# A change to a kernel

A Trainium2 kernel in raw Bass. Each change is traced through the code before it is run; then its result is given, and at the end why.

## The inputs

From the reference program:

~~~python
kernel_name = 'mk_decoder_preln_d1_seqx_r4_80fc40'
~~~

The reference program's inputs, by name, type and shape:

~~~text
x: float32 [8, 256, 512]
ctx_512: float32 [8, 256, 128]
L0_attn_Wq: float32 [512, 512]
L0_attn_Wkv: float32 [512, 256]
L0_attn_Wo: float32 [512, 512]
L0_attn_bo: float32 [512]
L0_ffn_gate_w: float32 [32, 512]
L0_ffn_gate_bias: float32 [32]
L0_ffn_w1: float32 [32, 512, 256]
L0_ffn_w2: float32 [32, 256, 512]
L0_ffn_w3: float32 [32, 512, 256]
L0_ffn_shared_gate: float32 [512, 512]
L0_ffn_shared_up: float32 [512, 512]
L0_ffn_shared_down: float32 [512, 512]
~~~

## The kernel

This version passes the check below. Parts that the changes do not touch are left out, as marked.

~~~python
import numpy as np
import concourse.bass as bass
from concourse import mybir
from contextlib import ExitStack
F32 = mybir.dt.float32
F32R = mybir.dt.float32r
BF16 = mybir.dt.bfloat16
U32 = mybir.dt.uint32
ALU = mybir.AluOpType
ACT = mybir.ActivationFunctionType
AX = mybir.AxisListType
P = 128
B, S, D = 8, 256, 512
N = B * S
NT = N // P
DC = D // P
H, KVH, HD = 16, 4, 32
# ... lines 18 to 20 left out
XH, XKV, XD = 32, 8, 16
XREP = XH // XKV
NE, TOPK, F, CAP = 32, 4, 256, 128
GRP = 4
EPG = NE // GRP
EPS = 1e-5
NEG = -1e30
# ... lines 28 to 35 stand in the diff
RING = 6
XRING = 3
PIECES = B * 6
# ... lines 39 to 78 left out
def build(nc, x, ctx, wq, wkv, wo, bo, gw, gb, w1, w2, w3, sg, su, sd,
          c_masks, c_mats, c_qrows, c_krows, c_small, c_token, c_slots, out):
    st = ExitStack()
    def sb(name, shape, dt=F32):
        return st.enter_context(nc.sbuf_tensor(name, shape, dt))
# ... lines 84 to 89 left out
    with st:
# ... lines 91 to 98 left out
        ones = sb("ones", [P, P])
# ... lines 100 to 103 left out
        token = sb("token", [P, NT], U32)
        gb_s = sb("gb_s", [P, NE])
# ... lines 106 to 112 stand in the diff
        def place(cols, dt=F32):
            a = arena[:, top[0]:top[0] + cols]
            top[0] += cols
            assert top[0] <= ARENA, top[0]
            if dt is not F32:
                a = a.bitcast(dt)
            return a
# ... lines 120 to 125 left out
        ctx_s = place(2 * P)
# ... lines 127 to 129 left out
        fetch_at = top[0]
# ... lines 131 to 136 left out
        qf = place(DC * SQ).rearrange("p (c n) -> p c n", c=DC)
        qh = place(DC * SQ, dt=F32R).rearrange("p (c n) -> p c n", c=DC)
        ql = place(DC * SQ, dt=F32R).rearrange("p (c n) -> p c n", c=DC)
# ... lines 140 to 151 stand in the diff
        e4 = [arena[:, a:a + 512] for a in (xt_at, xt_at + 512, xr_at, xr_at + 512)]
        tmp, junk_at = place(D), top[0]
        junk = place(D)
        sg_at = top[0]
# ... lines 156 to 158 left out
        ht_at = top[0]
        ht_sh = place(DC * S).rearrange("p (c n) -> p c n", c=DC)
        th_sh = place(S)
# ... lines 162 to 168 stand in the diff
        shift = {n: sb(f"shift{n}", [P, 2]) for n in (1, 3)}
        power = sb("power", [P, 2])
# ... lines 171 to 175 left out
        sc = sb("sc", [P, 2, NE])
# ... lines 177 to 180 left out
        eq = sb("eq", [P, 2, GRP, GRP])
        sel = sb("sel", [P, 2, GRP])
        v8 = sb("v8", [P, 2, 8])
# ... lines 184 to 190 stand in the diff
        sck, posk, drop, slot, wgt = (sb(n, [P, 2, TOPK]) for n in ("sck", "posk", "drop", "slot", "wgt"))
        tot = sb("tot", [P, 2])
        slot_u = sb("slot_u", [P, 2 * TOPK], U32)
        sdat = sb("sdat", [P, 2 * TOPK, 2], U32)
        def view(src, at_, cols):
# ... lines 196 to 205 stand in the diff
        th_e = [view(arena, junk_at + r * F, F) for r in range(2)]
        he = [view(arena, ht_at + DC * S + r * F, F) for r in range(2)]
        hte = [view(arena, ht_at + r * 2 * P, 2 * P).rearrange("p (c n) -> p c n", c=2) for r in range(2)]
        ye = ([view(arena, ox_at + r * D, D) for r in range(4)] + [view(res, (2 * 4 + r) * D, D) for r in range(2)])
        fetched = ([view(arena, fetch_at + r * D, D) for r in range(3)]
                   + [view(res, (2 * 2 + r) * D, D) for r in range(4)] + [view(arena, ht_at + 4 * P, D)]
                   + [view(res, (2 * slot_ + t) * D, D) for slot_ in (5, 0, 1) for t in range(2)])
        assert len(fetched) == FETCH and len(ye) == YR and 4 * D <= xr_at - ox_at and fetch_at + 3 * D <= xn3_at
        iw = sb("iw", [P, NE * 2], U32)
        id_f = sb("id_f", [P, PAIRED])
        twice = sb("twice", [P, 1])
        once_f = sb("once_f", [P, 1])
        once = sb("once", [P, PAIRED // 2], U32)
        f32r = qs[:].rearrange("p h n -> p (h n)")
        ones_r = view(f32r, 0, P)
        id_diag = view(f32r, P, P)
        same = view(f32r, 2 * P, P)
        y_hi, y_lo = (view(f32r, 3 * P + r * D, D) for r in range(2))
        w2_hi = view(f32r, 3 * P + 2 * D, 2 * D).rearrange("p (c n) -> p c n", c=2)
# ... lines 225 to 228 left out
        pt, qa, qx, va, vb = ps("pt", 1024), ps("qa", 1024), ps("qx", 1024), ps("va", 512), ps("vb", 512)
        abank = [qa[:, 0:512], qa[:, 512:1024]]
        xbank = [qx[:, 0:512], qx[:, 512:1024]]
        quad = abank + xbank
        duo = [qa, qx]
        piece_bank = [pt[:, 512:1024], abank[0], pt[:, 512:1024], va[:, :]]
        xo_bank = [va[:, :], va[:, :], pt[:, :]]
        names = """mats_in const_in ident_ready const_moved const_ready clear x_in x1_in wkv_in wq_in w_in shared_in ctx_in
# ... lines 237 to 243 stand in the diff
            sh_gu sh_th sh_free sh_sig sh_ga sh_h sh_down sh_added
            id_diag id_t same y_hi y_split twice_t pair_ready w2_hi w2_split ht_hi xe_t xe_tr up_done th_done ga_done h_done ht_t ht_ready down_done y_ready""".split()
        s = {n: sem(n) for n in names}
        final_out = [sem(f"final_out{b}") for b in range(B)]
        late_in = {b: sem(f"x{b}_in") for b in range(RING, B)}
        wg_in = [sem(f"wg_in{r}") for r in range(EU)]
# ... lines 250 to 252 left out
        def tile(b, t, n=1):
            at_ = b % RING * (2 * D) + t * D
            return res[:, at_:at_ + n * D]
# ... lines 256 to 260 left out
        def wait_evicted(engine, i):
            if i < POOLED:
                engine.wait_ge(s["sh_free"], i + 1)
            elif piece(i)[1]:
                engine.wait_ge(s["sh_h"], hiddens_before(i) + 1)
            else:
                engine.wait_ge(s["sh_added"], downs_before(i) + 1)
        def pieces_ending(k, v):
            at_ = v - (16 if k == 2 else 0)
# ... lines 270 to 283 left out
        def hold(engine, semaphore, count):
            if isinstance(count, int):
                engine.wait_ge(semaphore, count)
                return
            if engine.engine not in wait_register:
                wait_register[engine.engine] = engine.alloc_register("wait_count")
            engine.reg_mov(wait_register[engine.engine], count)
            engine.wait_ge(s["const_ready"], 1)
            engine.wait_ge(semaphore, wait_register[engine.engine])
        AT_QUERY = (-1, -1, -1, 1)
        AT_CONTEXT, AT_THIRD, AT_LOGITS, AT_TANH = 7, (11, 13), (20, 21), 22
# ... lines 295 to 299 left out
        LEAD = 5
        AT_OUT, AT_NORM, AT_FIRST = 20, 26, 25
# ... lines 302 to 315 stand in the diff
                sp.dma_start(dst, src).then_inc(s[signal], 16)
            rows = x.rearrange("b (u p) d -> p (b u) d", p=P)
# ... lines 318 to 320 left out
            def gate_or_up_in(e, a):
                sp.dma_start(h13[e % EU][:, a], (w1, w3)[a][e].rearrange("(c p) f -> p c f", c=DC)
                             ).then_inc(wg_in[e % EU], 16)
            def down_in(e):
                sp.dma_start(h2[e % EU], w2[e].rearrange("(c p) d -> p c d", c=2)).then_inc(wg_in[e % EU], 16)
            def expert_in(e):
                for a in range(2):
                    gate_or_up_in(e, a)
                down_in(e)
# ... lines 330 to 341 left out
            def later_loads():
# ... lines 343 to 348 left out
                sp.wait_ge(s["const_moved"], 1)
# ... lines 350 to 352 left out
            def _(k, a, x, g, n):
# ... lines 354 to 369 left out
                if a:
# ... lines 371 to 378 stand in the diff
                if k == B:
                    sp.wait_ge(s["n_t"], B)
                    sp.wait_ge(s["vx_ready"], B)
                    sp.wait_ge(s["kxs_in"], B * 96)
                    sp.wait_ge(s["qxs1_in"], B * 96)
                    sp.wait_ge(s["qxs2_in"], B * 96)
                    sp.wait_ge(s["st_unit"], B * AU)
# ... lines 386 to 395 stand in the diff
                    hold(sp, s["m_rows"], k + 1)
                    go(qs[100:101].bitcast(F32), nmh[:].bitcast(F32), "shift_in")
# ... lines 398 to 402 left out
                if a:
                    if x:
# ... lines 405 to 423 stand in the diff
                    sp.wait_ge(s["up_done"], e - EU + 1)
                    gate_or_up_in(e, 0)
                if e > EU:
                    sp.wait_ge(s["down_done"], e - EU)
                    down_in(e - 1)
                    sp.wait_ge(s["y_ready"], e - EU)
# ... lines 430 to 432 left out
        def _(pool):
# ... lines 434 to 445 left out
            nc.gpsimd.memset(vx, 1.0).then_inc(s["const_ready"], 1)
            pool.wait_ge(s["const_ready"], 1)
# ... lines 448 to 456 stand in the diff
                pool.wait_ge(s["sh_free"], i + 1)
                if up:
# ... lines 459 to 461 left out
                    nc.gpsimd.tensor_tensor(th_sh, th_sh, gate_sh, ALU.mult).then_inc(s["sh_ga"], 1)
# ... lines 463 to 465 left out
                    nc.gpsimd.tensor_tensor(ht_sh[:, m, :], th_sh, up_sh, ALU.mult).then_inc(s["sh_h"], 1)
# ... lines 467 to 474 left out
            def _(k, a, x, g, n):
# ... lines 476 to 495 left out
                if a and x:
# ... lines 497 to 505 stand in the diff
                        tokens_to_slots(k - 1, AT_SLOTS.index(v))
# ... lines 507 to 517 left out
            pool.wait_ge(s["sc_out"], B * 2 * TOPK * 16)
            pool.wait_ge(s["xnd_out"], B * 16)
            pool.wait_ge(s["ks_in"], B * 96)
            pool.wait_ge(s["x2"], B * 3)
            pool.wait_ge(s["slot_ready"], B)
# ... lines 523 to 532 left out
            pool.wait_ge(s["wo_done"], B * 2)
# ... lines 534 to 539 left out
            pool.wait_ge(s["sh_down"], B * 2)
# ... lines 541 to 559 left out
            for landed in pair_out:
                pool.wait_ge(landed, PAIRED // 2 * 16)
        @block.scalar
        def _(act):
            def copy(dst, src, signal, func=ACT.Copy, **kw):
                nc.scalar.activation(dst, src, func, **kw).then_inc(s[signal], 1)
# ... lines 566 to 618 left out
            def _(k, a, x, g, n):
# ... lines 620 to 634 left out
                def third_out(t):
                    act.wait_ge(s["t3_t"], 2 * k - 3 + t)
                    if k - 2 >= XRING:
                        act.wait_ge(s["sh_gu"], (k - 1 - XRING) * DC)
                    copy(xt3[:, (k - 2) % XRING, :, t * P:t * P + P],
                         pt[:, 0:512].rearrange("p (c n) -> p c n", c=DC), "xt3_ready")
                for v in range(XU):
                    if a and v == AT_CONTEXT - 3:
                        act.wait_ge(s["v_t"], k + 1)
                        copy(vs, va[:, 0:3 * P].rearrange("p (s n) -> p s n", s=3), "v_ready")
# ... lines 645 to 653 stand in the diff
                        third_out(AT_THIRD.index(v))
# ... lines 655 to 666 left out
                def cross(v):
                    act.wait_ge(s["xst_unit"], k * XU - XU + v + 1)
# ... lines 669 to 673 left out
                def pair_out(pair):
                    act.wait_ge(s["xpv_done"], k * XW - XW + pair * 4 + 4)
# ... lines 676 to 712 left out
                    tokens_out()
# ... lines 714 to 725 stand in the diff
                    act.wait_ge(s["up_done"], e - 1)
                copy(xgt[e % 2], pt[:, 0:D].rearrange("p (c n) -> p c n", c=DC), "xe_tr")
            for i in range(POOLED + 10, PIECES):
                shared_tanh(i)
            act.wait_ge(s["t3_t"], B * 2)
            act.wait_ge(s["xnd_out"], B * 16)
            act.wait_ge(s["x2"], B * 3)
            expert_tokens(0)
            for e in range(NE):
# ... lines 735 to 742 left out
                act.wait_ge(wg_in[e % EU], e // EU * 48 + 48)
# ... lines 744 to 747 left out
        def _(dve):
            v_ = nc.vector
            chain = {"base": 0, "n": 0}
            def link(ins):
                chain["n"] += 1
                ins.then_inc(s["dve"], 1)
                hold(dve, s["dve"], chain["base"] + chain["n"])
            def norm_tile(n, b, t):
                return v_.bn_stats(stats[n][0][:, t, :], tile(b, t))
            def norm_stats(n):
                bnst, mv, _ = stats[n]
# ... lines 759 to 764 left out
            def norm_apply(n, b, dst):
# ... lines 766 to 773 stand in the diff
                dve.wait_ge(s["abs_sum"], b * 3 + 3)
# ... lines 775 to 795 left out
            def choose_experts():
# ... lines 797 to 806 left out
                link(v_.tensor_tensor(oh[:], iota.unsqueeze(1).unsqueeze(1).broadcast_to([P, 2, TOPK, NE]),
                                      idf[:].unsqueeze(3).broadcast_to([P, 2, TOPK, NE]), ALU.is_equal))
# ... lines 809 to 816 stand in the diff
                link(v_.scalar_tensor_tensor(wgt[:], sck[:], 2.0, tot[:].unsqueeze(2).broadcast_to([P, 2, TOPK]),
                                             ALU.mult, ALU.mult))
            def take_slots(k):
                dve.wait_ge(s["pos_t"], k - 1)
                hold(dve, s["sc_out"], k * (2 * TOPK * 16) - 4 * TOPK * 16)
                count = xbank[0]
# ... lines 823 to 830 stand in the diff
                v_.tensor_copy(sdat[:, :, 1].bitcast(F32), wgt[:].rearrange("p t k -> p (t k)"))
# ... lines 832 to 856 left out
            def _(k, a, x, g, n):
                chain.update(base=chain["base"] + chain["n"], n=0)
                if a:
                    dve.wait_ge(s["vt_ready"], k + 1)
                    v_.tensor_tensor(kl, va[:, 0:S], kh.bitcast(F32), ALU.subtract).then_inc(s["k_split"], 1)
                def queries():
                    dve.wait_ge(s["q_t"], k + 1)
                    dve.wait_ge(s["cwb_ready"], k + 1)
                    v_.tensor_tensor(qf, qa[:].rearrange("p (c n) -> p c n", c=DC)[:, :, 0:SQ],
                                     cwb[:, GLOB:S].unsqueeze(1).broadcast_to([P, DC, SQ]), ALU.mult
# ... lines 867 to 873 stand in the diff
                    v_.reduce_max(mx[:, blk * H + q * 4:blk * H + q * 4 + 4],
                                  abank[1 - u % 2].rearrange("p (h n) -> p h n", h=4), AX.X).then_inc(s["s_max"], 1)
                def self_rows():
# ... lines 877 to 883 left out
                    v_.tensor_tensor(nml[:], nmx[:], nmh[:].bitcast(F32), ALU.subtract).then_inc(s["m_rows"], 1)
                def choice_free():
                    dve.wait_ge(s["th_ready"], k - 1)
                    hold(dve, s["pos_t"], k - 2)
                def cross_rows(half):
# ... lines 889 to 902 stand in the diff
                            if v == AT_QUERY[3] + 1:
# ... lines 904 to 918 left out
                else:
                    if a:
                        queries()
# ... lines 922 to 929 stand in the diff
                        for u in range(AU):
# ... lines 931 to 945 left out
                if a:
# ... lines 947 to 965 left out
                    for t in range(2):
                        dve.wait_ge(s["wo_done"], k * 2 + t + 1)
# ... lines 968 to 974 left out
                def cross_out(w):
                    tiles, half = (1, 0) if w < 2 else (2, 1)
                    dve.wait_ge(s["xo_t"], k * 3 - 3 + w + 1)
                    o = xo_bank[w].rearrange("p (h c) -> p h c", c=2 * XD)
                    heads = tiles * (XH // 2)
# ... lines 980 to 990 left out
                if a:
# ... lines 992 to 1002 stand in the diff
                    cross_out(2)
# ... lines 1004 to 1014 left out
            def split_down(e):
# ... lines 1016 to 1018 left out
                v_.tensor_tensor(w2_lo, h2[e % EU], w2_hi.bitcast(F32), ALU.subtract).then_inc(s["w2_split"], 1)
                dve.wait_ge(s["ht_hi"], e + 1)
                v_.tensor_tensor(ht_lo, va[:, 0:2 * P].rearrange("p (c n) -> p c n", c=2), ht_hi.bitcast(F32),
                                 ALU.subtract).then_inc(s["ht_ready"], 1)
# ... lines 1023 to 1026 left out
            def same_tokens(i):
# ... lines 1028 to 1033 left out
                v_.tensor_copy(once[:, i:i + 1], once_f[:]).then_inc(s["same"], 1)
            def split_second(i):
# ... lines 1036 to 1040 left out
                v_.tensor_tensor(y_lo, y, y_hi.bitcast(F32), ALU.subtract).then_inc(s["y_split"], 1)
            def join_pair(i):
                dve.wait_ge(s["twice_t"], i + 1)
                dst = ye[2 * i % YR]
                v_.tensor_tensor(dst, dst, xbank[1], ALU.add).then_inc(s["pair_ready"], 1)
# ... lines 1046 to 1051 left out
            for e in range(NE):
# ... lines 1053 to 1058 left out
                v_.scalar_tensor_tensor(he[e % 2], th_e[e % 2], 0.5, abank[e % 2][:, F:2 * F], ALU.mult,
                                        ALU.mult).then_inc(s["h_done"], 1)
# ... lines 1061 to 1075 left out
        def _(pe):
            mm, tr = nc.tensor.matmul, nc.tensor.transpose
            def transpose_norm(src, dst, signal, tiles=(0, 1)):
# ... lines 1079 to 1082 left out
                if 1 in tiles:
                    op.then_inc(s[signal], 1)
# ... lines 1085 to 1091 left out
            def shared_step(i, c):
# ... lines 1093 to 1103 left out
                if up:
                    w, part = ((sg_s, 0), (su_s, 1))[c // DC]
# ... lines 1106 to 1131 left out
            def _(k, a, x, g, n):
# ... lines 1133 to 1187 left out
                def context():
# ... lines 1189 to 1192 left out
                    op.then_inc(s["c_t"], 1)
                def self_scores(u):
# ... lines 1195 to 1202 left out
                    rows = SPLIT_ROWS + ALIBI_ROWS
# ... lines 1204 to 1210 left out
                def self_maxima():
                    pe.wait_ge(s["s_max"], k * AU + AU)
                    tr(pt[0:H, 0:P], mx[:, 0:H], ident[:])
                    tr(pt[0:H, 256:256 + P], mx[:, H:2 * H], ident[:]).then_inc(s["m_t"], 1)
                def cross_maxima(half):
                    pe.wait_ge(s["x_max"], k * XU - XU + half * 16 + 16)
# ... lines 1217 to 1226 left out
                def shared_slot(n_):
                    at_ = n_ - (16 if k == 2 else 0)
                    if k not in FIRST_PIECE or at_ < 0:
                        return
# ... lines 1231 to 1237 stand in the diff
                if x:
                    if a:
# ... lines 1240 to 1242 left out
                    if g and not (isinstance(k, int) and k == 2):
                        pe.wait_ge(s["slot_ready"], k - 2)
# ... lines 1245 to 1260 stand in the diff
                                    queries(ch)
                            if v == AT_CONTEXT - 3:
# ... lines 1263 to 1298 left out
                if a and not x:
                    keep_busy(4)
                    for u in range(AU):
                        self_scores(u)
# ... lines 1303 to 1331 stand in the diff
                        pe.wait_ge(s["e_ready"], k * AU + u - 1)
                    rows = SPLIT_ROWS + ALIBI_ROWS + SHIFT_ROWS
# ... lines 1334 to 1336 left out
                def weigh(q):
# ... lines 1338 to 1344 left out
                    for kind in range(6):
                        for h in range(4):
                            o = va[h * HD:h * HD + HD]
                            kw = dict(start=kind == 0, stop=kind == 5, skip_group_check=True,
                                      tile_position=(0, h * HD))
# ... lines 1350 to 1362 left out
                def project(t):
# ... lines 1364 to 1366 left out
                    op.then_inc(s["wo_done"], 1)
                def cross_back(w):
                    half = w // 2
                    pe.wait_ge(s["ox_ready"], k * 4 - 4 + 2 * half + 2)
                    if w == 1:
                        pe.wait_ge(s["x2"], k * 3 - 3 + w)
                    for i, t in enumerate((w,) if w < 2 else (0, 1)):
                        for m in range(4):
                            at_, kv = i * 512 + m * P, half * 4 + m
                            op = tr(xo_bank[w][:, at_:at_ + P], ox[:, kv * S + t * P:kv * S + t * P + P], ident[:])
                    op.then_inc(s["xo_t"], 1)
                if x:
                    if k == 1:
                        pe.wait_ge(s["clear"], 4)
                    pe.wait_ge(s["xshift1_in"], k * 32)
                    pe.wait_ge(s["vx_ready"], k)
# ... lines 1383 to 1390 stand in the diff
                    if not a:
                        shared_piece(POOLED)
                for j in range(AU):
# ... lines 1394 to 1400 stand in the diff
                    if a and j % 2 == 0 and j >= 2:
# ... lines 1402 to 1443 left out
                if g:
# ... lines 1445 to 1448 left out
                    mm(count[:, 2 * NE:3 * NE], onesb[:], chosen[:, 0:NE], start=False, stop=False,
                       skip_group_check=True)
                    mm(count[:, 2 * NE:3 * NE], onesb[:], chosen[:, NE:2 * NE], start=False, stop=True,
                       skip_group_check=True).then_inc(s["pos_t"], 1)
                if n:
# ... lines 1454 to 1460 stand in the diff
                    if not a:
                        shared_piece(POOLED + 1)
            def bring(e):
# ... lines 1464 to 1466 left out
                rows = fetched[e % FETCH].rearrange("p (c n) -> p c n", c=DC)
# ... lines 1468 to 1470 left out
            def spread_ids(i):
                pe.wait_ge(s["id_diag"], i + 1)
                pe.wait_ge(s["same"], i)
                mm(vb[:, 0:P], ones_r, id_diag, start=True, stop=True).then_inc(s["id_t"], 1)
            def shared_tokens(i):
# ... lines 1476 to 1479 left out
                mm(xbank[1], same, y_lo, start=False, stop=True).then_inc(s["twice_t"], 1)
# ... lines 1481 to 1492 left out
            pe.wait_ge(s["sh_added"], B * 2)
            bring(0)
            for e in range(NE):
                pe.wait_ge(wg_in[e % EU], e // EU * 48 + 48)
# ... lines 1497 to 1518 left out
_INS = ["x", "ctx_512", "L0_attn_Wq", "L0_attn_Wkv", "L0_attn_Wo", "L0_attn_bo", "L0_ffn_gate_w", "L0_ffn_gate_bias",
        "L0_ffn_w1", "L0_ffn_w2", "L0_ffn_w3", "L0_ffn_shared_gate", "L0_ffn_shared_up", "L0_ffn_shared_down"]
def kernel(**inputs):
# ... lines 1522 to 1527 left out
    given = {n: _np.asarray(inputs[n]) for n in _INS}
    given["L0_ffn_gate_w"] = given["L0_ffn_gate_w"].T
    wq = given["L0_attn_Wq"].reshape(D, H // DC, DC, HD)
    given["L0_attn_Wq"] = wq.transpose(0, 2, 3, 1).reshape(D, D)
# ... lines 1532 to 1538 stand in the diff
        arrays[f"in_{name}"] = a
# ... lines 1540 to 1544 left out
~~~

## The check

Each version is built for the chip and then run in the instruction-level simulator with its race detector on. The run must end, and the outputs must be finite and agree with the reference within bounds. A version can fail by a data race, a semaphore race, a deadlock, NaN or inf, wrong values, a read of memory that it has not written, or a refusal by the build. The simulator fills memory that was never written with NaN and refuses most reads of bytes that still belong to an earlier tile. The race detector takes semaphore waits and drains, with what follows from them, as order. Queue order serves between TensorE's matmuls and transposes, except in the row-tile case below; on another engine it does not order a compute instruction's write after an earlier compute instruction's read, whatever the distance. It also counts as data races, when nothing orders them, two engines on one PSUM bank and 32-partition quadrant, reads included; two matmuls from different row tiles of one tiling mode into one bank and quadrant; and two Pool instructions in which different Q7 cores both read or both write the same 16 partitions, the cores being counted from each operand's start partition. A wait on an engine's compute instruction covers its earlier compute instructions. Most reads of SBUF or PSUM bytes last written under another tensor's name are refused, padding included.

## Change 1, to the kernel above

~~~diff
--- before.py
+++ after.py
@@ -28,8 +28,10 @@
 SPLIT_ROWS = 3 * HD
 ALIBI_ROWS = 4
 SHIFT_ROWS = 2
-XSPLIT_ROWS = 6 * XD
-EU = 10
+XSPLIT_ROWS = 3 * XD
+XROWS = XSPLIT_ROWS + SHIFT_ROWS
+SIDE = 64
+EU = 8
 FETCH = 14
 YR = 6
 PAIRED = NE
@@ -106,7 +108,9 @@
         bo_s = sb("bo_s", [P, D])
         qs = sb("qs", [P, H, SQ], F32R)
         ks = sb("ks", [P, 2, KVH, P], F32R)
-        ARENA = 35328
+        qxs = sb("qxs", [P, XH // 2, S], F32R)
+        kxs = [sb(f"kxs{r}", [P, XKV // 2, S], F32R) for r in range(2)]
+        ARENA = 29568
         arena = sb("arena", [P, ARENA + XRING * DC * S])
         xt3 = arena[:, ARENA:].rearrange("p (b c n) -> p b c n", b=XRING, c=DC)
         top = [0]
@@ -140,12 +144,9 @@
         ox = arena[:, ox_at:ox_at + XKV * S]
         xr_at = top[0]
         xr = place(DC * S)
-        xp = [place(DC * S // 2, dt=BF16) for _ in range(3)]
-        kr = place(S)
-        kp = [place(S // 2, dt=BF16) for _ in range(3)]
-        qxs_at = top[0]
-        qxs = place(XH * S // 2, dt=BF16).rearrange("p (h n) -> p h n", h=XH)
-        kxs = [place(XKV * S // 2, dt=BF16).rearrange("p (h n) -> p h n", h=XKV) for _ in range(2)]
+        xp = [place(DC * S, dt=F32R) for _ in range(2)]
+        kp = [place(S, dt=F32R) for _ in range(2)]
+        vx_at = top[0]
         vx = place(2 * XKV * 2 * XD).rearrange("p (t h c) -> p t h c", t=2, h=XKV)
         ex_at = top[0]
         ex = [place(512) for _ in range(4)]
@@ -162,7 +163,8 @@
         gate_sh, up_sh = place(S), place(S)
         down_sh = arena[:, top[0] - 2 * S:top[0]]
         assert top[0] == ARENA, top[0]
-        nxh, nxl = ([sb(f"{n}{h}", [XH // 2, S], BF16) for h in range(2)] for n in ("nxh", "nxl"))
+        nxh, nxl = ([half_rows[h * 32:h * 32 + XH // 2] for h in range(2)]
+                    for half_rows in (sb("nxh", [SIDE, S], F32R), sb("nxl", [SIDE, S], F32R)))
         nmx = sb("nmx", [H, SQ])
         nmh, nml = sb("nmh", [H, SQ], F32R), sb("nml", [H, SQ], F32R)
         stats = {n: (sb(f"bnst{n}", [P, 2, 6]), sb(f"mv{n}", [P, 2, 2]), sb(f"rstd{n}", [P, 2])) for n in (1, 2, 3)}
@@ -184,7 +186,7 @@
         i8 = sb("i8", [P, 2, 8], U32)
         idf = sb("idf", [P, 2, TOPK])
         oh = sb("oh", [P, 2, TOPK, NE])
-        ohs = sb("ohs", [P, 2, TOPK, NE])
+        ohs = tmp[:, 0:2 * TOPK * NE].rearrange("p (t k e) -> p t k e", t=2, k=TOPK)
         chosen = sb("chosen", [P, 2 * NE], BF16)
         seen = sb("seen", [P, NE])
         pos = sb("pos", [P, 2, NE])
@@ -196,10 +198,10 @@
             return src[:, at_:at_ + cols]
         WCOLS = 3 * DC * F
         homes = ([(arena, r * WCOLS) for r in range(3)] + [(arena, xr_at)]
-                 + [(arena, qxs_at + r * WCOLS) for r in range(3)] + [(arena, sg_at + r * WCOLS) for r in range(2)]
+                 + [(arena, vx_at)] + [(arena, sg_at + r * WCOLS) for r in range(2)]
                  + [(arena, ARENA)])
-        assert len(homes) == EU and WCOLS <= XRING * DC * S and 3 * WCOLS <= fetch_at and xr_at + WCOLS <= qxs_at
-        assert qxs_at + 3 * WCOLS <= junk_at and sg_at + 2 * WCOLS <= ht_at
+        assert len(homes) == EU and WCOLS <= XRING * DC * S and 3 * WCOLS <= fetch_at and xr_at + WCOLS <= vx_at
+        assert vx_at + WCOLS <= junk_at and sg_at + 2 * WCOLS <= ht_at
         h13 = [view(src, at_, 2 * DC * F).rearrange("p (a c f) -> p a c f", a=2, c=DC) for src, at_ in homes]
         h2 = [view(src, at_ + 2 * DC * F, 2 * D).rearrange("p (c n) -> p c n", c=2) for src, at_ in homes]
         xgt = [view(arena, xn3_at + r * D, D).rearrange("p (c n) -> p c n", c=DC) for r in range(2)]
@@ -237,7 +239,7 @@
             ln1_stats ln2_stats ln3_stats ln1_rstd ln2_rstd ln3_rstd ln1_shift ln3_shift xn1 xn2 xn3 abs_sum diag x_t xt_ready cw_t
             cwb_ready k_t k_split vt_ready v_t v_ready q_t q_scaled q_hi q_split
             bo_added ks_in qs_in s_unit s_max m_t m_rows shift_in st_unit e_ready pv_done at_ready
-            wo_done c_t c_hi c_rem c_mid c_split vx_ready kxs_in n_t n_hi n_rem n_mid n_split
+            wo_done c_t c_hi c_split vx_ready kxs_in n_t n_hi n_split
             qxs1_in qxs2_in xs_unit x_max xm_t x_rows xshift1_in xshift2_in xst_unit xe_ready xpv_done ox_ready xo_t x2
             xnd_out t3_t xt3_ready g_t th_ready chosen dve iw_in
             pos_t slot_ready sdat_ready init_out sc_out
@@ -302,14 +304,21 @@
         XU = 32
         XW = XU // 2
         AU = 8
-        Q_ROWS = ((0, 0, "n_hi"), (1, 0, "n_hi"), (4, 0, "n_hi"), (2, 1, "n_mid"), (3, 1, "n_mid"), (5, 2, "n_split"))
+        Q_ROWS = ((0, 0, "n_hi"), (1, 0, "n_hi"), (2, 1, "n_split"))
         XHH = XH // 2
-        def query_half(engine, half, m, part):
-            engine.dma_start(qxs[m:XSPLIT_ROWS:6, half * XHH:half * XHH + XHH],
-                             xp[part][:, half * 2 * S:half * 2 * S + 2 * S]).then_inc(s[f"qxs{half + 1}_in"], 16)
-        def query_at(h):
-            c, h8 = h // 8, h % 8
-            return c // 2 * XHH + h8 * 2 + c % 2
+        XSLOTS = XH // 4
+        def query_half(engine, half, side, m, part):
+            rows = slice(side * SIDE + m, side * SIDE + XSPLIT_ROWS, 3)
+            engine.dma_start(qxs[rows, half * XSLOTS:half * XSLOTS + XSLOTS].bitcast(F32),
+                             xp[part].bitcast(F32)[side * SIDE:side * SIDE + SIDE, half * 2 * S:half * 2 * S + 2 * S]
+                             ).then_inc(s[f"qxs{half + 1}_in"], 16)
+        def cross_unit(v):
+            pair, side = v // 2, v % 2
+            return side, pair // 4, pair // 2 % 2, pair % 2 ^ side
+        def query_at(c, h4):
+            return c // 2 * XSLOTS + h4 * 2 + c % 2
+        def maximum_at(side, c, h4):
+            return c // 2 * XHH + side * XSLOTS + h4 * 2 + c % 2
         @block.sync
         def _(sp):
             def go(dst, src, signal):
@@ -371,8 +380,13 @@
                     sp.wait_ge(s["c_split"], k + 1)
                     if k >= 2:
                         sp.wait_ge(s["xst_unit"], k * XU - XU)
-                    for m, part in enumerate((0, 1, 0, 1, 2, 0)):
-                        go(kxs[k % 2][m:XSPLIT_ROWS:6], kp[part], "kxs_in")
+                    if k == 0:
+                        sp.wait_ge(s["clear"], 4)
+                    for m, part in enumerate((0, 1, 0)):
+                        for side in range(2):
+                            at_ = side * SIDE
+                            go(kxs[k % 2][at_ + m:at_ + XSPLIT_ROWS:3].bitcast(F32),
+                               kp[part].bitcast(F32)[at_:at_ + SIDE], "kxs_in")
                 if k + 1 in late_in:
                     sp.wait_ge(final_out[k + 1 - RING], 16)
                     sp.dma_start(tokens(k + 1), rows[:, 2 * k + 2:2 * k + 4]).then_inc(late_in[k + 1], 16)
@@ -386,10 +400,13 @@
                     for e in range(4):
                         expert_in(e)
                 def row_half(half):
-                    heads = slice(half * XHH, half * XHH + XHH)
+                    heads = slice(half * XSLOTS, half * XSLOTS + XSLOTS)
+                    last = SIDE + XSPLIT_ROWS
                     sp.wait_ge(s["x_rows"], k * 2 - 1 + half)
-                    go(qxs[96:97, heads], nxh[half][:], f"xshift{half + 1}_in")
-                    go(qxs[97:98, heads], nxl[half][:], f"xshift{half + 1}_in")
+                    go(qxs[XSPLIT_ROWS:last + 1:SIDE, heads].bitcast(F32), nxh[half].bitcast(F32),
+                       f"xshift{half + 1}_in")
+                    go(qxs[XSPLIT_ROWS + 1:last + 2:SIDE, heads].bitcast(F32), nxl[half].bitcast(F32),
+                       f"xshift{half + 1}_in")
                 if x:
                     row_half(0)
                 if a:
@@ -405,19 +422,19 @@
                         sp.wait_ge(s["xst_unit"], k * XU - XU // 2)
                     for m, part, signal in Q_ROWS:
                         sp.wait_ge(s[signal], k + 1)
-                        query_half(sp, 0, m, part)
+                        for side in range(2):
+                            query_half(sp, 0, side, m, part)
                     if x:
                         sp.wait_ge(s["xst_unit"], k * XU)
-                    for m, part, _ in Q_ROWS[:3]:
-                        query_half(sp, 1, m, part)
+                    for m, part, _ in Q_ROWS:
+                        query_half(sp, 1, 0, m, part)
             sp.wait_ge(s["xpv_done"], B * XW)
             sp.wait_ge(s["x2"], B * 3)
-            for e in range(4, 7):
-                expert_in(e)
+            expert_in(4)
             for b in range(POOLED // 6, B):
                 sp.wait_ge(s["sh_added"], b * 2 + 2)
                 sp.dma_start(out_rows[:, b * 2:b * 2 + 2], tokens(b)).then_inc(final_out[b], 16)
-            for e in range(7, EU):
+            for e in range(5, EU):
                 expert_in(e)
             for e in range(EU, NE + 1):
                 if e < NE:
@@ -448,9 +465,9 @@
             norm_scale(1, 1)
             norm_shift(1, 1)
             pool.wait_ge(s["ln1_shift"], 1)
-            for n, (place_, value) in enumerate(((kxs[0][96:P], 0.0), (kxs[0][96:98], 1.0), (kxs[1][96:P], 0.0),
-                                                 (kxs[1][96:98], 1.0))):
-                nc.gpsimd.memset(place_, value).then_inc(s["clear"], 1)
+            for n, (r, at_) in enumerate((r, at_) for r in range(2) for at_ in (SIDE // 2, SIDE + SIDE // 2)):
+                nc.gpsimd.tensor_copy(kxs[r][at_:at_ + SIDE // 2], ones[at_:at_ + SIDE // 2, 0:1].unsqueeze(2)
+                                      .broadcast_to([SIDE // 2, XKV // 2, S])).then_inc(s["clear"], 1)
                 pool.wait_ge(s["clear"], n + 1)
             def shared_out(i):
                 b, up, m = piece(i)
@@ -497,9 +514,6 @@
                     pool.wait_ge(s["q_hi"], k + 1)
                     nc.gpsimd.tensor_tensor(ql, qf, qh.bitcast(F32), ALU.subtract).then_inc(s["q_split"], 1)
                 for v in range(XU):
-                    if a and x and v == AT_CONTEXT + 6:
-                        pool.wait_ge(s["c_mid"], k + 1)
-                        nc.gpsimd.tensor_tensor(kp[2], kr, kp[1], ALU.subtract).then_inc(s["c_split"], 1)
                     for i in pieces_ending(k, v):
                         shared_out(i)
                     if k > 2 and v in AT_SLOTS:
@@ -645,9 +659,6 @@
                     if a and v == AT_CONTEXT + 1:
                         act.wait_ge(s["c_t"], k + 1)
                         copy(kp[0], va[:, 0:S], "c_hi")
-                    if a and v == AT_CONTEXT + 3:
-                        act.wait_ge(s["c_rem"], k + 1)
-                        copy(kp[1], kr, "c_mid")
                     if g and v in AT_THIRD:
                         if not x and v == AT_THIRD[1]:
                             shared_tanh(POOLED + 4)
@@ -714,12 +725,13 @@
                 if a:
                     if x:
                         act.wait_ge(s["xst_unit"], k * XU)
-                    for m, part, signal in Q_ROWS[3:]:
+                    for m, part, signal in Q_ROWS:
                         act.wait_ge(s[signal], k + 1)
-                        query_half(act, 1, m, part)
+                        query_half(act, 1, 1, m, part)
                 if a:
                     act.wait_ge(s["ctx_in"], k * 16 + 16)
-                    copy(vx[:, :, :, 0:XD], ctx_s.rearrange("p (t c h) -> p t h c", t=2, h=XKV), "vx_ready")
+                    copy(vx.rearrange("p t (s h) c -> p (t s) h c", s=2)[:, :, :, 0:XD],
+                         ctx_s.rearrange("p (u c h) -> p u h c", u=4, c=XD), "vx_ready")
             def expert_tokens(e):
                 act.wait_ge(s["xe_t"], e + 1)
                 if e >= 2:
@@ -766,8 +778,8 @@
                 _, mv, rstd = stats[n]
                 dve.wait_ge(s[f"ln{n}_rstd"], b + 1)
                 for t in range(2):
-                    by_dim = dst[:, t * D:t * D + D].rearrange("p (c d h) -> p c h d", c=DC, d=XD)
-                    op = v_.tensor_scalar(by_dim, tile(b, t).rearrange("p (c h d) -> p c h d", c=DC, d=XD),
+                    by_dim = dst[:, t * D:t * D + D].rearrange("p (c d h) -> p c h d", c=XKV, d=XD)
+                    op = v_.tensor_scalar(by_dim, tile(b, t).rearrange("p (c h d) -> p c h d", c=XKV, d=XD),
                                           mv[:, t, 0:1], rstd[:, t:t + 1], ALU.subtract, ALU.mult)
                 op.then_inc(s[f"xn{n}"], 1)
             def token_weights(b):
@@ -809,8 +821,8 @@
                 with nc.allow_low_precision(reason="each sum is 0 or 1"):
                     v_.reduce_sum(chosen[:].rearrange("p (t e) -> p t e", t=2), oh[:].rearrange(
                         "p t k e -> p t e k"), AX.X).then_inc(s["chosen"], 1)
-                link(v_.tensor_tensor(ohs[:], oh[:], sc[:].unsqueeze(2).broadcast_to([P, 2, TOPK, NE]), ALU.mult))
-                link(v_.reduce_sum(sck[:], ohs[:], AX.X))
+                link(v_.tensor_tensor(ohs, oh[:], sc[:].unsqueeze(2).broadcast_to([P, 2, TOPK, NE]), ALU.mult))
+                link(v_.reduce_sum(sck[:], ohs, AX.X))
                 link(v_.reduce_sum(tot[:], sck[:], AX.X))
                 link(v_.tensor_scalar(tot[:], tot[:], 1e-20, None, ALU.add))
                 link(v_.reciprocal(tot[:], tot[:]))
@@ -823,8 +835,8 @@
                 link(v_.tensor_tensor(pos[:], count[:, 0:2 * NE].rearrange("p (t e) -> p t e", t=2),
                                       seen[:].unsqueeze(1).broadcast_to([P, 2, NE]), ALU.add))
                 v_.tensor_tensor(seen[:], seen[:], count[:, 2 * NE:3 * NE], ALU.add)
-                link(v_.tensor_tensor(ohs[:], oh[:], pos[:].unsqueeze(2).broadcast_to([P, 2, TOPK, NE]), ALU.mult))
-                link(v_.reduce_sum(posk[:], ohs[:], AX.X))
+                link(v_.tensor_tensor(ohs, oh[:], pos[:].unsqueeze(2).broadcast_to([P, 2, TOPK, NE]), ALU.mult))
+                link(v_.reduce_sum(posk[:], ohs, AX.X))
                 link(v_.tensor_scalar(drop[:], posk[:], CAP - 0.5, 1e6, ALU.is_gt, ALU.mult))
                 link(v_.scalar_tensor_tensor(slot[:], idf[:], float(CAP), posk[:], ALU.mult, ALU.add))
                 link(v_.tensor_tensor(slot[:], slot[:], drop[:], ALU.add))
@@ -867,7 +879,7 @@
                                      ).then_inc(s["q_scaled"], 1)
                 def context_rem():
                     dve.wait_ge(s["c_hi"], k + 1)
-                    v_.tensor_tensor(kr, va[:, 0:S], kp[0], ALU.subtract).then_inc(s["c_rem"], 1)
+                    v_.tensor_tensor(kp[1], va[:, 0:S], kp[0].bitcast(F32), ALU.subtract).then_inc(s["c_split"], 1)
                 def self_max(u):
                     q, blk = u // 2, u % 2
                     dve.wait_ge(s["s_unit"], k * AU + u + 1)
@@ -889,14 +901,14 @@
                     dve.wait_ge(s["xm_t"], k * 2 - 1 + half)
                     dve.wait_ge(s[f"xshift{half + 1}_in"], k * 32 - 32)
                     rows = (vb, pt)[half][0:XHH, 0:S]
-                    link(v_.tensor_scalar(nxh[half][:], rows, -1.0, None, ALU.mult))
-                    v_.scalar_tensor_tensor(nxl[half][:], rows, -1.0, nxh[half][:], ALU.mult, ALU.subtract
+                    link(v_.tensor_scalar(nxh[half], rows, -1.0, None, ALU.mult))
+                    v_.scalar_tensor_tensor(nxl[half], rows, -1.0, nxh[half].bitcast(F32), ALU.mult, ALU.subtract
                                             ).then_inc(s["x_rows"], 1)
                 if x:
                     for v in range(XU):
-                        kv, t, half = v // 4, v // 2 % 2, v % 2
+                        side, c, t, hh = cross_unit(v)
                         dve.wait_ge(s["xs_unit"], k * XU - XU + v + 1)
-                        col = t * XH + query_at(kv * 4 + half * 2)
+                        col = t * XH + maximum_at(side, c, hh * 2)
                         v_.reduce_max(mxx[:, col:col + 3:2], xbank[v % 2].rearrange("p (h n) -> p h n", h=2), AX.X
                                       ).then_inc(s["x_max"], 1)
                         if a:
@@ -922,8 +934,6 @@
                         dve.wait_ge(s["q_hi"], k + 1)
                         v_.tensor_tensor(ql, qf, qh.bitcast(F32), ALU.subtract).then_inc(s["q_split"], 1)
                         context_rem()
-                        dve.wait_ge(s["c_mid"], k + 1)
-                        v_.tensor_tensor(kp[2], kr, kp[1], ALU.subtract).then_inc(s["c_split"], 1)
                 if a:
                     if not x:
                         dve.wait_ge(s["const_moved"], 1)
@@ -992,11 +1002,7 @@
                     dve.wait_ge(s["n_t"], k + 1)
                     v_.tensor_copy(xp[0], pt[:]).then_inc(s["n_hi"], 1)
                     dve.wait_ge(s["n_hi"], k + 1)
-                    v_.tensor_tensor(xr, pt[:], xp[0], ALU.subtract).then_inc(s["n_rem"], 1)
-                    hold(dve, s["n_rem"], k + 1)
-                    v_.tensor_copy(xp[1], xr).then_inc(s["n_mid"], 1)
-                    dve.wait_ge(s["n_mid"], k + 1)
-                    v_.tensor_tensor(xp[2], xr, xp[1], ALU.subtract).then_inc(s["n_split"], 1)
+                    v_.tensor_tensor(xp[1], pt[:], xp[0].bitcast(F32), ALU.subtract).then_inc(s["n_split"], 1)
                 if g:
                     take_slots(k)
                 if x:
@@ -1231,7 +1237,7 @@
                     if a and at_ == PIECE_SLOTS:
                         pe.wait_ge(s["q_scaled"], k + 1)
                     if a and n_ == 3 * PIECE_SLOTS:
-                        pe.wait_ge(s["c_rem"], k + 1)
+                        pe.wait_ge(s["c_split"], k + 1)
                     if n_ == 0:
                         pe.wait_ge(s["x2"], k * 3 - 3)
                     shared_step(FIRST_PIECE[k] + at_ // PIECE_SLOTS, at_ % PIECE_SLOTS)
@@ -1245,16 +1251,21 @@
                     pe.wait_ge(s["kxs_in"], k * 96)
                     pe.wait_ge(s["qxs1_in"], k * 96)
                     for v in range(XU):
-                        kv, t, half = v // 4, v // 2 % 2, v % 2
                         if v == XU // 2:
                             pe.wait_ge(s["qxs2_in"], k * 96)
-                        if v >= 2:
-                            pe.wait_ge(s["x_max"], k * XU - XU + v - 1)
-                        for h in range(2):
-                            op = mm(xbank[v % 2][:, h * S:h * S + S],
-                                    qxs[0:XSPLIT_ROWS, query_at(kv * 4 + half * 2 + h), t * P:t * P + P],
-                                    kxs[1 - k % 2][0:XSPLIT_ROWS, kv, :], start=True, stop=True)
-                        op.then_inc(s["xs_unit"], 1)
+                        if v % 2 == 0:
+                            if v >= 2:
+                                pe.wait_ge(s["x_max"], k * XU - XU + v)
+                            for h in range(2):
+                                for side in range(2):
+                                    _, c, t, hh = cross_unit(v + side)
+                                    rows = slice(side * SIDE, side * SIDE + XSPLIT_ROWS)
+                                    op = mm(xbank[side][:, h * S:h * S + S],
+                                            qxs[rows, query_at(c, hh * 2 + h), t * P:t * P + P],
+                                            kxs[1 - k % 2][rows, c, :], start=True, stop=True,
+                                            tile_position=(side * SIDE, 0))
+                                    if h == 1:
+                                        op.then_inc(s["xs_unit"], 1)
                         if a:
                             for ch in range(DC):
                                 if v == AT_QUERY[ch]:
@@ -1303,29 +1314,33 @@
                     self_maxima()
                     keep_busy(5)
                 def xkeyed(v):
-                    kv, t, half = v // 4, v // 2 % 2, v % 2
-                    if v >= 2:
-                        pe.wait_ge(s["xe_ready"], k * XU - XU + v - 1)
-                    h = query_at(kv * 4 + half * 2)
-                    mm(xbank[v % 2], kxs[1 - k % 2][0:XSPLIT_ROWS + SHIFT_ROWS, kv, t * P:t * P + P],
-                       qxs[0:XSPLIT_ROWS + SHIFT_ROWS, h:h + 3:2, :], start=True, stop=True).then_inc(s["xst_unit"], 1)
+                    for side in range(2):
+                        _, c, t, hh = cross_unit(v + side)
+                        if v >= 2:
+                            pe.wait_ge(s["xe_ready"], k * XU - XU + v + side - 1)
+                        rows = slice(side * SIDE, side * SIDE + XROWS)
+                        h = query_at(c, hh * 2)
+                        mm(xbank[side], kxs[1 - k % 2][rows, c, t * P:t * P + P], qxs[rows, h:h + 3:2, :],
+                           start=True, stop=True, tile_position=(side * SIDE, 0)).then_inc(s["xst_unit"], 1)
                 def xweigh(w):
-                    kv, t = w // 2, w % 2
                     pe.wait_ge(s["xe_ready"], k * XU - XU + 2 * w + 2)
                     if w >= 4 and w % 4 == 0:
                         pe.wait_ge(s["ox_ready"], k * 4 - 4 + w // 4)
-                    for g4 in range(XREP):
-                        at_ = g4 * 32
-                        op = mm(vb[at_:at_ + 32, kv % 2 * S:kv % 2 * S + S], vx[:, t, kv, :],
-                                ex[(2 * w + g4 // 2) % 4][:, g4 % 2 * S:g4 % 2 * S + S], start=t == 0, stop=t == 1,
-                                tile_position=(0, at_))
+                    for h in range(2):
+                        for v in (2 * w, 2 * w + 1):
+                            side, c, t, hh = cross_unit(v)
+                            at_ = (hh * 2 + h) * 32
+                            op = mm(vb[at_:at_ + 32, side * S:side * S + S], vx[:, t, side * (XKV // 2) + c, :],
+                                    ex[v % 4][:, h * S:h * S + S], start=t == 0, stop=t == 1,
+                                    tile_position=(0, at_), skip_group_check=True)
                     op.then_inc(s["xpv_done"], 1)
                 def cross(v):
                     if v == XU // 2:
                         pe.wait_ge(s["xshift2_in"], k * 32)
-                    xkeyed(v)
-                    if v >= 3 and v % 2 == 1:
-                        xweigh((v - 3) // 2)
+                    if v % 2 == 0:
+                        xkeyed(v)
+                        if v >= 2:
+                            xweigh(v // 2 - 1)
                 def keyed(u):
                     q, blk = u // 2, u % 2
                     if u >= 2:
@@ -1383,8 +1398,8 @@
                     for v in range(LEAD):
                         for n_ in HELD[v] if v < len(HELD) else ():
                             shared_slot(n_)
-                        if v < 2:
-                            pe.wait_ge(s["x_max"], k * XU - 1 + v)
+                        if v == 0:
+                            pe.wait_ge(s["x_max"], k * XU)
                         cross(v)
                         if v == 1:
                             cross_maxima(1)
@@ -1394,7 +1409,7 @@
                     if a:
                         if j == 0:
                             pe.wait_ge(s["shift_in"], k * 32 + 32)
-                            pe.wait_ge(s["c_rem"], k + 1)
+                            pe.wait_ge(s["c_split"], k + 1)
                         keyed(j)
                     if x:
                         cross(LEAD + j)
@@ -1454,7 +1469,7 @@
                     keys(k + 1)
                 if x:
                     if a:
-                        pe.wait_ge(s["n_rem"], k + 1)
+                        pe.wait_ge(s["n_split"], k + 1)
                     if not a:
                         wait_evicted(pe, POOLED)
                     cross_back(2)
@@ -1532,7 +1547,7 @@
     wk, wv = given["L0_attn_Wkv"][:, :P], given["L0_attn_Wkv"][:, P:]
     wk = wk.reshape(D, KVH, HD).transpose(0, 2, 1).reshape(D, P)
     given["L0_attn_Wkv"] = _np.concatenate([wk, wv], 1)
-    given["ctx_512"] = given["ctx_512"].reshape(B, S, XKV, XD).transpose(0, 1, 3, 2).reshape(B, S, P)
+    given["ctx_512"] = given["ctx_512"].reshape(B, S, XKV // 2, 2, XD).transpose(0, 1, 3, 4, 2).reshape(B, S, P)
     given.update(constants())
     for name, a in given.items():
         a = _np.ascontiguousarray(a)
~~~

### Trace

1. Hunks in order.
 - XSPLIT_ROWS 96→48, XROWS 50, SIDE 64, EU 10→8.
 - qxs and kxs become own F32R tensors; ARENA is 29568; xp and kp have two F32R parts; kr and the third parts go.
 - nxh/nxl become halves of 64-partition F32R tensors.
 - `ohs` becomes a view of `tmp`.
 - homes and asserts: `vx_at` replaces three qxs_at homes.
 - Semaphores c_rem, c_mid, n_rem, n_mid go.
 - Q_ROWS, query_half, cross_unit, query_at, maximum_at are new.
 - SP: kxs moves, row_half, query halves, final `expert_in(4)`, `range(5, EU)`.
 - Pool: ones copied into kxs; the third key split goes.
 - ACT: mid copy removed, query halves, vx layout.
 - DVE: norm layout, ohs views, key split, cross rows, maxima, query split.
 - PE: scores, xkeyed, xweigh, cross and waits, all by sides.
 - Host: ctx order.

2. Does the arena still close on `assert top[0] == ARENA`? xp goes from 3*512 to 2*1024 columns (+512). kr and kp go from 256+384 to 512 (-128). qxs and kxs leave (-4096-2048). Sum -5760, and 35328-5760 = 29568. In bytes per partition, the arena loses 23040, qxs adds 8192, the two kxs add 8192, and ohs gives back 1024. The total falls.

3. Do the home asserts hold? WCOLS = 3*4*256 = 3072. xr+xp+kp = 1024+2048+512 = 3584, above 3072. After vx_at come vx 512, ex 2048 and tmp 512, so junk_at = vx_at+3072 exactly. Homes count 3+1+1+2+1 = 8 = EU. The build accepts them.

4. Key rows: `tensor_copy` on Pool fills partitions 32:64 and 96:128 of both kxs from ones. SP waits `clear` 4 at k == 0 before the DMAs replace 32..47 and 96..111 and leave 48,49 and 112,113 at 1.0. Three parts times two sides times 16 is 96 per batch, matching `kxs_in, k * 96`. Are the rows read all written? Scores read 48 rows per side; xkeyed reads 50. Query rows 48,49 and 112,113 come from row_half, whose slice 48:113:64 gives exactly 48 and 112; the other is 49:114:64. Half 0 is written before `xshift1_in` reaches 32, half 1 before `xshift2_in` does.

5. Query counts: half 0 gets three parts times two sides on SP, 96. Half 1 gets three from SP for side 0 and three from ACT for side 1, again 96. All increments must arrive for the full count, so neither wait is met early.

6. Score order, v = 0: pair 0, side 0 gives (0,0,0,0), side 1 gives (1,0,0,1). The row tiles at 0 and 64 write xbank[0] and xbank[1], separate banks, so the row-tile conflict does not arise. At v = 2 the PE wait is x_max k*32-30, both previous maxima. At v = 16 c becomes 2, in the second half, behind qxs2_in. At v = 30, c = 3. Closed.

7. xkeyed at v = 2: side 0 waits xe_ready for one unit, side 1 for two. Each protects its own xbank. The last cross call with work is v = 30, which also does xweigh(14), as odd v = 31 did before; the tail stays hidden.

8. xweigh writes vb, 512 fp32 columns, one bank. For c = 0: w = 0 is t = 0, side 0 hh 0 in quadrants 0,1 and side 1 hh 1 in quadrants 2,3 at columns 256:512. w = 1 is t = 0, side 0 hh 1 in quadrants 2,3 at columns 0:256, again with start. Does that start touch side 1's group? PSUM in the Trainium skill says a first matmul clears the bits of the whole bank over the quadrants it writes. So the bits of side 1 in quadrants 2,3 are cleared. At w = 2, t = 1, start false, side 1 hh 1 meets clear bits and overwrites its t = 0 sum. Quadrants 0,1 at w = 1 are started for side 1 and clear side 0's sum in the same way. The old order finished t = 0 and t = 1 of one kv before starting the other. `skip_group_check=True` silences a check and does not keep the bits. This yields finite wrong attention, provided the run gets to the comparison.

9. `ohs` in `tmp`: who else writes those bytes? tmp occupies vx_at+2560 to vx_at+3072, and ohs is its first 2*4*32 = 256 columns. Home 4 spans vx_at to vx_at+3072; its h2 is `at_ + 2 * DC * F`, vx_at+2048 to +3072. So `down_in(4)` covers all of ohs. Formerly home 6 covered tmp too, but ohs was a separate tensor.

10. Is `expert_in(4)` held behind the last use of ohs? SP waits `xpv_done` B*XW and `x2` B*3, that is 128 and 24. x2 24 comes from cross_out(2) in round k = 8. The routing of batch k-2 runs in round k: `take_slots` waits `pos_t` k-1, and `slot_ready` ends at B, so the last routing is round k = 9. There choose_experts writes ohs by `ohs, oh[:], sc[:]` and reduces it into sck; take_slots writes it again and reduces into posk. Batch 7's routing needs its residual finished, so it comes after x2 24.

11. Could another wait save it? Between x2 and the DMA stands only the call itself. No slot_ready, chosen or dve wait is printed for SP there. The waits at k == B are n_t, vx_ready, kxs_in, qxs counts and st_unit, all earlier than round 9's routing. SP lines 354 to 369 are left out; nothing printed gives them such a wait. DVE has no wait on wg_in before its routing either. The DMA into tmp and DVE's ohs write and read are therefore unordered in both directions.

12. Correction of scope for step 8: it needs the numeric comparison, whereas step 11 is met by the race detector while the run goes on.

13. Weighing: the space, row counts and semaphore totals close. Two faults remain: lost context sums in vb, and the weight load of expert 4 against the last batch's ohs. The second does not depend on timing and is reported as unordered access ahead of any output check, so a data race is the forecast, with wrong values behind it.

Verdict before the run: it fails with a data race (chance of passing: 4 in 100).

### Result

The version failed with a data race.

~~~text
RaceCondition: Single-core race (core 0)
WRITE(arena) without proper synchronization with prior op WRITE(arena) that updates wg_in4 to 48, but this WRITE only waited on wg_in4 >= 0. The prior op is SDMA packets on HWDGE queue of SP (qSPDynamicHW) engines 0,1,2,3,4,5,6,7,8,9,10,11,12,13,14,15 (#294 on engine 0).
Prior Instruction I-490 :  SP DMACopy out=[dt.float32@arena_set+20096:[[32640, 128], [512, 2], [1, 512]]] in=[dt.float32@in_L0_ffn_w2_set+524288:[[512, 128], [65536, 2], [1, 512]]] queue=qSPDynamicHW mode=Copy oob_is_err=True cce_op=AluOpType.bypass single_packet=False ant_dge_precooked=True  update:S[wg_in4]+=16
Current Instruction I-5382 : DVE TensorTensor out=[dt.float32@arena_set+20608:[[32640, 128], [1, 256]]] in=[dt.float32@oh_set:[[256, 128], [1, 256]], dt.float32@sc_set:[[64, 128], [32, 2], [0, 4], [1, 32]]] op=AluOpType.mult  update:S[dve]++1
~~~

## Why change 1 failed

Another version passed the same check. Against the failing version (the hunks that bear on the fault; one other is left out):

~~~diff
--- before.py
+++ after.py
@@ -185,8 +185,8 @@
         v8 = sb("v8", [P, 2, 8])
         i8 = sb("i8", [P, 2, 8], U32)
         idf = sb("idf", [P, 2, TOPK])
-        oh = sb("oh", [P, 2, TOPK, NE])
-        ohs = tmp[:, 0:2 * TOPK * NE].rearrange("p (t k e) -> p t k e", t=2, k=TOPK)
+        oh = sb("oh", [P, 2, TOPK, NE], BF16)
+        ohs = sb("ohs", [P, 2, TOPK, NE])
         chosen = sb("chosen", [P, 2 * NE], BF16)
         seen = sb("seen", [P, NE])
         pos = sb("pos", [P, 2, NE])
@@ -821,8 +821,8 @@
                 with nc.allow_low_precision(reason="each sum is 0 or 1"):
                     v_.reduce_sum(chosen[:].rearrange("p (t e) -> p t e", t=2), oh[:].rearrange(
                         "p t k e -> p t e k"), AX.X).then_inc(s["chosen"], 1)
-                link(v_.tensor_tensor(ohs, oh[:], sc[:].unsqueeze(2).broadcast_to([P, 2, TOPK, NE]), ALU.mult))
-                link(v_.reduce_sum(sck[:], ohs, AX.X))
+                link(v_.tensor_tensor(ohs[:], oh[:], sc[:].unsqueeze(2).broadcast_to([P, 2, TOPK, NE]), ALU.mult))
+                link(v_.reduce_sum(sck[:], ohs[:], AX.X))
                 link(v_.reduce_sum(tot[:], sck[:], AX.X))
                 link(v_.tensor_scalar(tot[:], tot[:], 1e-20, None, ALU.add))
                 link(v_.reciprocal(tot[:], tot[:]))
@@ -835,8 +835,8 @@
                 link(v_.tensor_tensor(pos[:], count[:, 0:2 * NE].rearrange("p (t e) -> p t e", t=2),
                                       seen[:].unsqueeze(1).broadcast_to([P, 2, NE]), ALU.add))
                 v_.tensor_tensor(seen[:], seen[:], count[:, 2 * NE:3 * NE], ALU.add)
-                link(v_.tensor_tensor(ohs, oh[:], pos[:].unsqueeze(2).broadcast_to([P, 2, TOPK, NE]), ALU.mult))
-                link(v_.reduce_sum(posk[:], ohs, AX.X))
+                link(v_.tensor_tensor(ohs[:], oh[:], pos[:].unsqueeze(2).broadcast_to([P, 2, TOPK, NE]), ALU.mult))
+                link(v_.reduce_sum(posk[:], ohs[:], AX.X))
                 link(v_.tensor_scalar(drop[:], posk[:], CAP - 0.5, 1e6, ALU.is_gt, ALU.mult))
                 link(v_.scalar_tensor_tensor(slot[:], idf[:], float(CAP), posk[:], ALU.mult, ALU.add))
                 link(v_.tensor_tensor(slot[:], slot[:], drop[:], ALU.add))
@@ -1331,7 +1331,7 @@
                             side, c, t, hh = cross_unit(v)
                             at_ = (hh * 2 + h) * 32
                             op = mm(vb[at_:at_ + 32, side * S:side * S + S], vx[:, t, side * (XKV // 2) + c, :],
-                                    ex[v % 4][:, h * S:h * S + S], start=t == 0, stop=t == 1,
+                                    ex[v % 4][:, h * S:h * S + S], start=w % 4 == 0, stop=w % 4 == 3,
                                     tile_position=(0, at_), skip_group_check=True)
                     op.then_inc(s["xpv_done"], 1)
                 def cross(v):
~~~

`ohs = tmp[:, 0:2 * TOPK * NE]` puts the routing scratch in the arena. The homes now include `(arena, vx_at)`, index 4. The message gives down weights at column 20096, that is `vx_at + 2048`, so `vx_at` is 18048. They cover 20096 to 21120. `tmp` starts at `vx_at + 2560` = 20608, where I-5382 writes 256 columns, all inside.

SP issues `expert_in(4)` after `xpv_done` B*XW and `x2` B*3. `choose_experts` and `take_slots` of the last batch still run after that. I-490 is the expert 4 load (`524288` = 4*256*512). I-5382, the `sc` product of `choose_experts`, waited on `wg_in4 >= 0`. That it belongs to the last batch is likely.

In the passing kernel, home 6 also covered `tmp`, but `ohs` was its own tensor, so routing never touched the home. The repair makes `ohs` its own `sb` tensor again and uses `ohs[:]` in both routines. That removes the shared bytes, so it is a cure.

The deciding rule is in the message and the Trainium skill's architecture overview: engines run in parallel, and unsynchronised access to the same memory is a real hazard. A chip could spoil expert 4's weights or the routing sums; not run.

The trace in hindsight. The forecast was right. Steps 9 to 11 decided it, and the message confirms the pair.

Step 1 lists `Q_ROWS`, `query_half` and `query_at` as new. The diff rewrites all three, and only `cross_unit` and `maximum_at` in that list are new.

Step 2 is false. "qxs adds 8192": `[P, XH // 2, S]` in F32R is 16*256*4 = 16384 bytes. "The total falls": -23040 + 16384 + 8192 - 1024 = +512, so it rises; nxh and nxl take 2048 before and after.

Step 11 rested partly on SP lines left out; the result settles that no wait there ordered the pair.

Step 8's second fault agrees with the Trainium skill's PSUM page, but this run stopped before any comparison. The passing version does not have it: `start=w % 4 == 0` clears each quadrant once, and w = 1 then overwrites clear bits.

To carry over. When a scratch tensor is moved into a shared arena to save space, check it against every later reuse of those columns, and check that the reuse waits for the scratch's last user, not only for the old tenant's.
